# Cross-attention, causal self-attention and gated experts over latent queries

A Trainium2 kernel in raw Bass, and a series of changes to it. Each change is traced through the code, then its result is given.

Each tile handles two batches of 64 queries, and each batch walks its 1601 keys in 13 key tiles, so a tile has 26 steps. In a step TensorE forms scores in `bank`, ScalarE exponentiates them into one half of `probs`, GpSimd (VectorE for the last batch) adds them into `prob_sum`, and TensorE weighs `v_sb` into bank `O`. Between these, units for the following batch (K, V, M for maxima, X for the shift) and for the previous tile's later layers pass through a ring of five PSUM banks. TensorE raises `filled` for each unit, and its reader raises `read_act` or `read_dve`, which later waits count. A prologue prepares batch 0, and the experts run after the last tile.

## The inputs

The reference program's inputs, by name, type and shape:

~~~text
x: float32 [8, 64, 256]
ctx_1024: float32 [8, 1601, 256]
L0_xattn_Wq: float32 [256, 256]
L0_xattn_bq: float32 [256]
L0_xattn_Wk: float32 [256, 256]
L0_xattn_bk: float32 [256]
L0_xattn_Wv: float32 [256, 256]
L0_xattn_bv: float32 [256]
L0_xattn_Wo: float32 [256, 256]
L0_xattn_bo: float32 [256]
L0_attn_key: float32 [4, 512, 256]
L0_attn_value: float32 [4, 512, 256]
L0_attn_in_proj_weight: float32 [768, 256]
L0_attn_out_proj_weight: float32 [256, 256]
L0_ffn_Wg: float32 [256, 8]
L0_ffn_bg: float32 [8]
L0_ffn_W1: float32 [8, 256, 1024]
L0_ffn_b1: float32 [8, 1024]
L0_ffn_W2: float32 [8, 1024, 256]
L0_ffn_b2: float32 [8, 256]
~~~

## The kernel

This version passes the check below. Parts that the changes do not touch are left out, as marked.

~~~python
from contextlib import ExitStack
import concourse.bass as bass
from concourse import mybir
F32 = mybir.dt.float32
F32R = mybir.dt.float32r
BF16 = mybir.dt.bfloat16
ACT = mybir.ActivationFunctionType
ALU = mybir.AluOpType
AX = mybir.AxisListType
P = 128
B, Q, D = 8, 64, 256
S = 1601
H, DK = 16, 16
DC = D // P
HG = P // DK
G = H // HG
PAIRS = HG // 2
TOK = B * Q
TT = TOK // P
KT = -(-S // P)
ROWS = [min(P, S - P * k) for k in range(KT)]
CW = 402
CH = [0, 400, 800, S - CW]
NC = len(CH)
EDGE = [0] + [c + CW for c in CH]
ROW_TILES = 1
RT = P // ROW_TILES
RH = HG // ROW_TILES
E, HID = 8, 1024
HC = HID // P
EPS = 1e-5
SCALE = 0.25
FAR = -1e30
STEPS = 2 * KT
CONST_DMAS, LATE_DMAS = 2, 6
CONSTS_MADE = 4
RING = 5
TILE_LINKS = 23
K_UNITS = G * NC
PIECES = 4
PIECE = DC * HID // PIECES
K_AT = {k: [k] for k in range(K_UNITS)}
V_AT = {2: [0, 1]} | {k: [k - 1] for k in range(3, KT)}
def in_order(counts):
    return {k: range(sum(n for j, n in counts.items() if j < k), sum(n for j, n in counts.items() if j <= k))
            for k in counts}
M_PAIRS = K_UNITS * PAIRS // ROW_TILES
M_AT = in_order({1: 4, 2: 2, 3: 4, 4: 2, 5: 4, 6: 4, 7: 2, 8: 4, 9: 4, 10: 2})
SPLIT_AT = {2: (1, 3), 6: (2, 0), 8: (2, 1), 10: (2, 2)}
FIRST_K = {0: [0, 1], 1: [2, 3], 2: [4, 5], 3: [6, 7]}
FIRST_V = {1: [0], 2: [1], 3: [2, 3], 4: [4, 5], 5: [6, 7], 6: [8, 9], 7: [10], 8: [11]}
FIRST_M = in_order({1: 4, 2: 4, 3: 6, 4: 6, 5: 4, 6: 4, 7: 4})
FIRST_SPLIT = {0: [(0, 0), (0, 1)], 1: [(0, 2)], 2: [(0, 3)], 5: [(1, 0)], 7: [(1, 1)], 8: [(1, 2)]}
FIRST_STEPS = 10
SHIFT_AT = KT - 1
LAST_V_AT = 1
CHAIN_AT = {3: ["y1"], 5: ["xt1"], 6: ["qk", "v"], 8: ["s0"], 10: ["st00", "st01"], 12: ["s1"], 13: ["st10", "st11"],
            15: ["o0"], 16: ["o1"], 19: ["y2"], 21: ["xt2"], 22: ["router"], 24: ["gt"], 25: ["b2"]}
CHAIN_AT_LAST = {2: ["y1"], 4: ["xt1"], 5: ["qk", "v"], 7: ["s0"], 8: ["st00", "st01"], 10: ["s1"],
                 11: ["st10", "st11"], 12: ["o0", "o1"], 14: ["y2"], 16: ["xt2"], 17: ["router"], 19: ["gt"],
                 20: ["b2"]}
CHAIN_ALONE = {0: ["y1"], 2: ["xt1"], 3: ["qk", "v"], 5: ["s0", "s1"], 6: ["st00", "st01"], 7: ["st10", "st11"],
               8: ["o0"], 9: ["o1"], 11: ["y2"], 13: ["xt2"], 14: ["router"], 16: ["gt"], 17: ["b2"]}
SPLIT_W_AT = [5, 6, 7, 8, 9, 10, 11, 12]
FIRST_EXPERT_AT = [1, 2, 4, 7, 8, 10, 11, 12]
HALF = TT // 2
AFTER_WEIGHING = {"V", "VL"}
def both_tiles(pairs):
    return [("M", ROW_TILES * u + r) for u in pairs for r in range(ROW_TILES)]
READ_BY_ACT = {"v", "V", "VL", "X", "xt1", "qk", "st00", "st01", "st10", "st11", "xt2", "router", "gt"}
class Units:
    def __init__(self, before, batch_after, chain, own=True, after_shift=len(V_AT[SHIFT_AT])):
        chain = chain or {}
        self.chain = chain
        self.after_shift = after_shift
        self.before = before
# ... lines 77 to 87 left out
    def counts(self, n):
        a = sum(self.by_act[:n])
        return n, a, n - a
    def total(self):
        return self.counts(len(self.by_act))
    def wait_filled(self, eng, sem, n):
        eng.wait_ge(sem, self.before[0] + n + 1)
    def wait_read_act(self, eng, by_act, kind):
        n = next(n for s in range(STEPS) for n, k, _ in self.at[s] if k == kind)
        eng.wait_ge(by_act, self.before[1] + self.counts(n + 1)[1])
    def wait_shift(self, eng, by_act, bi):
        if bi == 0:
            eng.wait_ge(by_act, self.before[1] - self.after_shift)
        else:
            n = max(n for s in range(KT) for n, kind, _ in self.at[s] if kind == "X")
            eng.wait_ge(by_act, self.before[1] + self.counts(n + 1)[1])
    def wait_keys(self, eng, by_dve, bi):
        if bi == 0:
            eng.wait_ge(by_dve, self.before[2])
        else:
            n = max(n for s in range(KT) for n, kind, _ in self.at[s] if kind == "K")
            eng.wait_ge(by_dve, self.before[2] + self.counts(n + 1)[2])
    def wait_free(self, eng, by_act, by_dve, n):
        if n < RING:
            if n == 0 and not (isinstance(self.before[1], int) and self.before[1] == 0):
                eng.wait_ge(by_act, self.before[1])
                eng.wait_ge(by_dve, self.before[2])
            return
        a, d = self.counts(n - RING + 1)[1:]
        if self.by_act[n - RING]:
            eng.wait_ge(by_act, self.before[1] + a)
        else:
            eng.wait_ge(by_dve, self.before[2] + d)
def alternate(a, b):
    row = []
    while a or b:
        row += a[:1] + b[:1]
        a, b = a[1:], b[1:]
    return row
def step_units(k, own, following, chain):
    m = both_tiles(M_AT.get(k, [])) if following else []
    if following and k == SHIFT_AT:
        m = [("X", g) for g in range(G)]
    others = [("K", u) for u in K_AT.get(k, [])] if following else []
    others += [(c, 0) for c in chain]
    row = m + others
    ahead = len(m[:2])
    row += [("VL", KT - 1)] if own and k == LAST_V_AT else []
    row += [("V", u) for u in V_AT.get(k, [])] if following else []
    return ahead, row
def unit_of_max(u):
    c, rest = divmod(u, G * PAIRS)
    g, rest = divmod(rest, PAIRS)
    i, r = divmod(rest, ROW_TILES)
    width = EDGE[c + 1] - EDGE[c]
    return c, g, r * (PAIRS // ROW_TILES) + i, width + width % 2
def add(a, b, times=1):
    return tuple(x + times * y for x, y in zip(a, b))
def runs():
# ... lines 147 to 160 left out
    def middle(t):
        return Units(add(start, middle_total, t - 1), 2, CHAIN_AT)
# ... lines 163 to 165 left out
PROLOGUE, FIRST, MIDDLE, LAST, TAIL = runs()
def perceiver_kernel(nc, x, ctx_t, w_t, wg_t, biases, bo_row, bg_row, w1, b1, w2, b2, eye, masks, causal, out):
    stack = ExitStack()
    with stack:
        def sem(name):
            return stack.enter_context(nc.semaphore(name))
        def sb(name, shape, dt=F32, where=stack):
            return where.enter_context(nc.sbuf_tensor(name, shape, dt))
# ... lines 174 to 256 left out
            h_raw = sb("h_raw", [P, 2, TOK], F32, moe)
            h_hi = sb("h_hi", [P, 4, TOK], F32R, moe)
            h_lo = sb("h_lo", [P, 4, TOK], F32R, moe)
            qbd2_alone = sb("qbd2_alone", [P, G, HG, Q], F32, moe)
            shift2_alone = sb("shift2_alone", [P, G * PAIRS, P], BF16, moe)
            raw_sb = [raw_0, sb("raw_1", [P, 2, DC * HID], F32, moe)]
            w_hi = [w_hi_0, sb("w_hi_1", [P, 2, DC * HID], F32R, moe)]
            w_lo = [w_lo_0, sb("w_lo_1", [P, 2, DC * HID], F32R, moe)]
        bank = stack.enter_context(nc.psum_tensor("bank", [P, 8, 512], F32))
        UNIT, O = G, 7
        consts_in = sem("consts_in")
        late_in = sem("late_in")
        kv_weights_in = sem("kv_weights_in")
        weights_in = sem("weights_in")
        x_in = sem("x_in")
        ctx_in = [sem(f"ctx_in{i}") for i in range(2)]
        consts_made = sem("consts_made")
        exponent_made = sem("exponent_made")
        kv_weights_split = sem("kv_weights_split")
# ... lines 276 to 314 left out
        h_split = sem("h_split")
        y_chunk = sem("y_chunk")
        y_taken = sem("y_taken")
        stored = sem("stored")
        block = stack.enter_context(nc.Block())
        def chunk_of_all(e, c):
            return (e + 1) * HC + c
        def is_first(b):
            return isinstance(b, int) and b == 0
        def sum_probabilities(engine, eng, b, k, s):
            n = b * KT + k
            eng.wait_ge(exp_done, n + 1)
            if k == 0:
                if not is_first(b):
                    eng.wait_ge(denom_done, b)
                acc = zero[:, 0:1].broadcast_to([P, G * 512])
            else:
                eng.wait_ge(summed, n)
                acc = prob_sum[0:ROWS[k], :]
            engine.tensor_tensor(prob_sum[0:ROWS[k], :], probs[0:ROWS[k], s % 2, :], acc[0:ROWS[k]],
                                 ALU.add).then_inc(summed, 1)
        @block.sync
        def _(sp):
            sp.dma_start(x_all[:, :, :], x).then_inc(x_in, 16)
            def load(b, c):
                if not (is_first(b) and c < 2):
                    sp.wait_ge(ctx_lo_done, b * NC + c - 1)
                sp.dma_start(ctx_raw[:, c % 2, :, 0:EDGE[c + 1] - EDGE[c]],
                             ctx_t[b, :, :, EDGE[c]:EDGE[c + 1]]).then_inc(ctx_in[c % 2], 16)
            def load_expert(e, i):
                sp.dma_start(raw_sb[i][:, 0], w1[e]).then_inc(w_in[i], 16)
                sp.dma_start(raw_sb[i][:, 1], w2[e]).then_inc(w_in[i], 16)
            sp.dma_start(w_raw[:, :, :, :], w_t[:, 6:8]).then_inc(kv_weights_in, 16)
            sp.dma_start(ident[:, :], eye).then_inc(consts_in, 16)
            load(0, 0)
            sp.dma_start(bias_sb[:, :, :], biases).then_inc(consts_in, 16)
            load(0, 1)
            for dst, src in ((bo_sb[:, :], bo_row), (bg_sb[:, :], bg_row), (wg_sb[:, :, :], wg_t),
                             (b1_sb[:, :, :], b1), (b2_sb[:, :], b2), (causal_sb[:, :], causal)):
                sp.dma_start(dst, src).then_inc(late_in, 16)
            for c in range(2, NC):
                load(0, c)
            for c in range(NC):
                load(1, c)
            with sp.Fori(1, TT) as t:
                for bi in range(2):
                    for c in range(NC):
                        load(2 * t + bi, c)
            sp.wait_ge(scores_done, (B - 1) * KT + LAST_V_AT + 2)
            load_expert(0, 0)
            sp.wait_ge(denom_done, B)
            load_expert(1, 1)
            with sp.Fori(1, E // 2) as p:
                for i in range(2):
                    sp.wait_ge(w_split, (2 * p + i - 1) * 2 * PIECES)
                    load_expert(2 * p + i, i)
            sp.wait_ge(y_taken, E + 1)
            sp.dma_start(out, x_all[:, :, :]).then_inc(stored, 16)
            sp.wait_ge(stored, 16)
        @block.gpsimd
        def _(pool):
            nc.gpsimd.memset(zero[:, :], 0.0).then_inc(consts_made, 1)
            nc.gpsimd.memset(neg_half[:, :], -0.5).then_inc(exponent_made, 1)
            nc.gpsimd.memset(ones_bf[:, :], 1.0).then_inc(consts_made, 1)
            nc.gpsimd.memset(ones_f[:, :], 1.0).then_inc(consts_made, 1)
            pool.dma_start(mask_sb[:, :], masks).then_inc(weights_in, 16)
            pool.dma_start(w_sb[:, 0], w_t[:, 0]).then_inc(weights_in, 16)
            pool.dma_start(w_sb[:, 1:6], w_t[:, 1:6]).then_inc(weights_in, 16)
            pool.wait_ge(exponent_made, 1)
            def inverse_root(n, width=1):
                pool.wait_ge(stats_ready, n)
                nc.gpsimd.tensor_tensor(rstd[:, 0:width], var_eps[:, 0:width], neg_half[:, 0:width],
                                        ALU.pow).then_inc(rstd_ready, 1)
            inverse_root(1, TT)
            pool.wait_ge(consts_made, CONSTS_MADE)
            pool.wait_ge(rstd_ready, 1)
            def tile(t, more, chain):
                for s in range(STEPS):
                    bi, k = divmod(s, KT)
                    b = 2 * t + bi
                    if not more == bi == 1:
                        sum_probabilities(nc.gpsimd, pool, b, k, s)
                    if "y1" in chain.get(s, []):
                        inverse_root(2 * t)
                    if "y2" in chain.get(s, []):
                        inverse_root(2 * t + 1)
            tile(0, 2, {})
            with pool.Fori(1, TT - 1) as t:
                tile(t, 2, CHAIN_AT)
            tile(TT - 1, 1, CHAIN_AT_LAST)
            inverse_root(2 * TT)
            inverse_root(2 * TT + 1)
        @block.scalar
        def _(act):
            def split_hi(b, c):
                act.wait_ge(ctx_in[c % 2], 16 * (2 * b + c // 2 + 1))
                nc.scalar.activation(ctx_hi[:, :, EDGE[c]:EDGE[c + 1]], ctx_raw[:, c % 2, :, 0:EDGE[c + 1] - EDGE[c]],
                                     ACT.Copy).then_inc(ctx_hi_done, 1)
            def unit(units, n, kind, u, t, b, parity):
                if kind == "M" or kind in ("y1", "s0", "s1", "o0", "o1", "y2", "b2"):
                    return
                src = bank[:, UNIT + n % RING, :]
                units.wait_filled(act, filled, n)
                if kind == "K":
                    c, g = divmod(u, G)
                    nc.scalar.activation(k_hi[parity][:, g, EDGE[c]:EDGE[c + 1]], src[:, EDGE[c] - CH[c]:CW],
                                         ACT.Identity, bias=bias_sb[:, 1, g:g + 1]).then_inc(k_hi_done, 1)
                elif kind in ("V", "VL"):
                    nc.scalar.activation(v_sb[0:ROWS[u], u * D:u * D + D], src[0:ROWS[u], 0:D],
                                         ACT.Copy).then_inc(read_act, 1)
                elif kind == "X":
                    nc.scalar.activation(shift_rows[:, parity, u, :], src, ACT.Copy,
                                         scale=1.0 / RT).then_inc(read_act, 1)
                elif kind == "xt1":
                    nc.scalar.activation(xn_t[:, :, :].rearrange("p c n -> p (c n)"), src[:, 0:D],
                                         ACT.Copy).then_inc(read_act, 1)
                elif kind == "qk":
                    nc.scalar.activation(k2_t[:, :, :], src[:, G * P:2 * G * P].rearrange("p (g n) -> p g n", g=G),
                                         ACT.Copy)
                    nc.scalar.activation(q2_t[:, :, :], src[:, 0:G * P].rearrange("p (g n) -> p g n", g=G),
                                         ACT.Copy, scale=SCALE).then_inc(read_act, 1)
                elif kind == "v":
                    nc.scalar.activation(v2[:, :], src[:, 0:D], ACT.Copy).then_inc(read_act, 1)
                elif kind.startswith("st"):
                    bi, g = int(kind[2]), int(kind[3])
                    rows = slice(bi * Q, bi * Q + Q)
                    nc.scalar.activation(probs2[rows, g * 512:g * 512 + 512], src[rows, :], ACT.Exp)\
                        .then_inc(read_act, 1)
                elif kind == "xt2":
                    nc.scalar.activation(xn_t[:, :, :].rearrange("p c n -> p (c n)"), src[:, 0:D],
                                         ACT.Copy).then_inc(read_act, 1)
                    act.wait_ge(read_act, units.before[1] + units.counts(n + 1)[1])
                    nc.scalar.activation(xn2_hi[:, :, bass.ds(t * P, P)], xn_t[:, :, :], ACT.Copy)\
                        .then_inc(xn2_hi_done, 1)
                elif kind == "router":
                    act.wait_ge(negmax_ready, t + 1)
                    nc.scalar.activation(logits[:, :], src[:, 0:E], ACT.Exp, bias=row_max[:, :],
                                         accum_out=row_sum[:, :]).then_inc(read_act, 1)
                elif kind == "gt":
                    nc.scalar.activation(gates_t[:, :], src[0:E, 0:P], ACT.Copy).then_inc(read_act, 1)
            def step(units, s, t, b, parity):
                for late in (False, True):
                    for n, kind, u in units.at[s]:
                        if (kind in AFTER_WEIGHING) == late and not (kind == "X" and units is not PROLOGUE):
                            unit(units, n, kind, u, t, b, parity)
            def prepare(k):
                for b, c in FIRST_SPLIT.get(k, []) if k else []:
                    split_hi(b, c)
                step(PROLOGUE, k, 0, 0, 0)
            for b, c in FIRST_SPLIT[0]:
                split_hi(b, c)
            act.wait_ge(consts_in, CONST_DMAS * 16)
            act.wait_ge(consts_made, CONSTS_MADE)
            act.wait_ge(xt_psum, 1)
            nc.scalar.activation(xn_all_t[:, :, :], bank[:, 0:DC, :], ACT.Copy).then_inc(xt_ready, 1)
            prepare(0)
            act.wait_ge(q_psum, 1)
            for g in range(G):
                nc.scalar.activation(q_hi[:, :, g, :], bank[:, g, :].rearrange("p (b q) -> p b q", b=B),
# ... lines 474 to 476 left out
            def split_w(i, count, j):
                w, part = divmod(j, PIECES)
                if j == 0:
                    act.wait_ge(w_in[i], count)
                at = slice(part * PIECE, part * PIECE + PIECE)
                nc.scalar.activation(w_hi[i][:, w, at], raw_sb[i][:, w, at], ACT.Copy).then_inc(w_hi_done, 1)
            def gelu(e, c, n, at, width, wait):
                act.wait_ge(h_psum, n + 1)
                if wait:
                    act.wait_ge(h_split, n - 1)
                nc.scalar.activation(h_raw[:, c % 2, 0:width], bank[:, at, 0:width],
                                     ACT.Gelu, bias=b1_sb[:, bass.ds(e, 1), c:c + 1].rearrange("p a b -> p (a b)"))\
                    .then_inc(h_ready, 1)
            def tile(t, units, more):
                for s in range(STEPS):
                    bi, k = divmod(s, KT)
                    b = 2 * t + bi
                    n = b * KT + k
                    if k == SHIFT_AT:
                        for m, kind, u in units.at[s][:units.ahead[s]]:
                            unit(units, m, kind, u, t - 1, b + 1, (bi + 1) % 2)
                    act.wait_ge(scores_done, n + 1)
                    if not (is_first(b) and k < 2):
                        act.wait_ge(pv_done, n - 1)
                        act.wait_ge(summed, n - 1)
                    nc.scalar.activation(probs[0:ROWS[k], s % 2, :].rearrange("p (g n) -> p g n", g=G),
                                         bank[0:ROWS[k], 0:G, :], ACT.Exp,
                                         scale=SCALE).then_inc(exp_done, 1)
                    step(units, s, t - 1, b + 1, (bi + 1) % 2)
                    if more == bi == 1 and k in SPLIT_W_AT:
                        split_w(0, 32, SPLIT_W_AT.index(k))
                    if k in SPLIT_AT and (more == 2 or more > bi and SPLIT_AT[k][0] == 1):
                        split_hi(b + SPLIT_AT[k][0], SPLIT_AT[k][1])
            tile(0, FIRST, 2)
            with act.Fori(1, TT - 1) as t:
                tile(t, MIDDLE(t), 2)
            tile(TT - 1, LAST, 1)
            act.wait_ge(late_in, LATE_DMAS * 16)
            for s in range(STEPS):
                for m, kind, u in TAIL.at[s]:
                    unit(TAIL, m, kind, u, TT - 1, B, 0)
                if s in FIRST_EXPERT_AT:
                    c = FIRST_EXPERT_AT.index(s)
                    gelu(0, c, c, c % 2, HALF * P, c >= 2)
            def experts(p, more):
                for i in range(2):
                    e = 2 * p + i
                    for c in range(HC):
                        gelu(e, c, chunk_of_all(e, c), c % 4, HALF * P if is_first(p) and i == 0 else TOK, True)
                        if i == 0 or more:
                            if c == PIECES and not (is_first(p) and i == 0):
                                act.wait_ge(y_chunk, chunk_of_all(e, 0))
                            split_w((i + 1) % 2, 32 * (p + 1 + i), c)
            experts(0, True)
# ... lines 531 to 534 left out
        def _(dve):
            links = [0, 0]
            def link(ins):
                links[0] += 1
                ins.then_inc(dve_step, 1)
                dve.wait_ge(dve_step, links[1] + links[0])
            def statistics(src, at=0):
                link(nc.vector.bn_stats(stats[:, at, :], src))
                nc.vector.memset(unused[:, :], 0.0)
                link(nc.vector.bn_aggr(mean_var[:, at, :], stats[:, at, :]))
            def normalize(dst, src, n, done, at=0):
                dve.wait_ge(rstd_ready, n)
                nc.vector.tensor_scalar(dst, src, mean_var[:, at, 0:1], rstd[:, at:at + 1], ALU.subtract,
                                        ALU.mult).then_inc(done, 1)
            def split_lo(b, c):
                dve.wait_ge(ctx_hi_done, b * NC + c + 1)
                nc.vector.tensor_tensor(ctx_lo[:, :, EDGE[c]:EDGE[c + 1]], ctx_raw[:, c % 2, :, 0:EDGE[c + 1] - EDGE[c]],
                                        ctx_hi[:, :, EDGE[c]:EDGE[c + 1]].bitcast(F32),
                                        ALU.subtract).then_inc(ctx_lo_done, 1)
            def own_heads(src, read, count):
                both = src.rearrange("p (w s q) -> p w s q", w=2 * G, s=2)
                link(nc.vector.tensor_scalar(odd, both[:, :, 1, :], mask_sb[:, HG + 1:HG + 2], None, ALU.mult))
                nc.vector.scalar_tensor_tensor(out=own, in0=both[:, :, 0, :], scalar=mask_sb[:, HG:HG + 1],
                                               in1=odd, op0=ALU.mult, op1=ALU.add).then_inc(read, 1)
                dve.wait_ge(read, count)
            def divide_heads(dst, done):
                link(nc.vector.reciprocal(own[:, G:2 * G, :], own[:, G:2 * G, :]))
                nc.vector.tensor_tensor(dst, own[:, 0:G, :], own[:, G:2 * G, :], ALU.mult).then_inc(done, 1)
            def on_diagonal(dst, values, done):
                nc.vector.tensor_tensor(dst, ident[:, :].unsqueeze(1).broadcast_to([P, G * PAIRS, P]),
                                        values.unsqueeze(2).broadcast_to([P, G * PAIRS, P]), ALU.mult).then_inc(done, 1)
            def spread_own_queries(bi, dst):
                nc.vector.tensor_tensor(
                    dst[:, :, :, :], q2_t[:, :, bi * Q:bi * Q + Q].unsqueeze(2).broadcast_to([P, G, HG, Q]),
                    mask_sb[:, 0:HG].unsqueeze(1).unsqueeze(3).broadcast_to([P, G, HG, Q]),
                    ALU.mult).then_inc(qbd2_ready, 1)
            def spread_queries(b, parity):
                mask = row_mask[:, :].unsqueeze(1).unsqueeze(3).broadcast_to([P, G, RH, Q])
                for part, dst in ((q_hi, qbd_hi), (q_lo, qbd_lo)):
                    values = part[:, bass.ds(b, 1)].rearrange("p b g q -> p (b g) q").bitcast(F32)
                    ins = nc.vector.tensor_tensor(dst[:, parity], values.unsqueeze(2).broadcast_to([P, G, RH, Q]),
                                                  mask, ALU.mult)
                ins.then_inc(qbd_ready, 1)
            def unit(units, n, kind, u, t, b, parity):
                src = bank[:, UNIT + n % RING, :]
                if kind == "K":
                    c, g = divmod(u, G)
                    dve.wait_ge(k_hi_done, b * K_UNITS + u + 1)
                    nc.vector.scalar_tensor_tensor(
                        out=k_lo[parity][:, g, EDGE[c]:EDGE[c + 1]], in0=src[:, EDGE[c] - CH[c]:CW],
                        scalar=bias_sb[:, 1, g:g + 1], in1=k_hi[parity][:, g, EDGE[c]:EDGE[c + 1]].bitcast(F32),
                        op0=ALU.add, op1=ALU.subtract).then_inc(read_dve, 1)
                elif kind == "router":
                    units.wait_filled(dve, filled, n)
                    nc.vector.tensor_reduce(row_max[:, :], src[:, 0:E], AX.X, ALU.max, negate=True)\
                        .then_inc(negmax_ready, 1)
                elif kind == "xt2":
                    dve.wait_ge(xn2_hi_done, t + 1)
                    nc.vector.tensor_tensor(xn2_lo[:, :, bass.ds(t * P, P)], xn_t[:, :, :],
                                            xn2_hi[:, :, bass.ds(t * P, P)].bitcast(F32), ALU.subtract)
                if kind in READ_BY_ACT or kind == "K":
                    return
                units.wait_filled(dve, filled, n)
                if kind == "M":
                    c, g, j, width = unit_of_max(u)
                    nc.vector.tensor_reduce(maxes[:, g * PAIRS + j, c:c + 1], src[:, 0:width], AX.X,
                                            ALU.max).then_inc(read_dve, 1)
                elif kind in ("y1", "y2"):
                    x_tile = x_all[:, bass.ds(t, 1), :].rearrange("p a n -> p (a n)")
                    nc.vector.tensor_tensor(x1[:, :], src[:, 0:D], x_tile if kind == "y1" else x1[:, :],
                                            ALU.add).then_inc(read_dve, 1)
                elif kind in ("s0", "s1"):
                    nc.vector.tensor_tensor(masked[:, :, :], src.rearrange("p (n k) -> p n k", k=Q),
                                            causal_sb[:, :].unsqueeze(1).broadcast_to([P, G * PAIRS, Q]),
                                            ALU.add).then_inc(read_dve, 1)
                elif kind in ("o0", "o1"):
                    bi = int(kind[1])
                    own_heads(src, read_dve, units.before[2] + units.counts(n + 1)[2])
                    divide_heads(o2_t[:, :, bi * Q:bi * Q + Q], o2_ready)
                elif kind == "b2":
                    x_tile = x_all[:, bass.ds(t, 1), :].rearrange("p a n -> p (a n)")
                    nc.vector.tensor_tensor(x_tile, x1[:, :], src[:, 0:D], ALU.add).then_inc(read_dve, 1)
                    nc.vector.memset(unused[:, :], 0.0).then_inc(tile_done, 1)
            def after_units(units, s, *kinds):
                for n, kind, _ in units.at[s]:
# ... lines 620 to 623 left out
                    if kind in ("y1", "y2"):
                        statistics(x1[:, :])
                        nc.vector.tensor_scalar(var_eps[:, 0:1], mean_var[:, 0, 1:2], EPS, None,
                                                ALU.add).then_inc(stats_ready, 1)
                    elif kind in ("s0", "s1"):
                        link(nc.vector.tensor_reduce(neg_max2[:, :], masked[:, :, :], AX.X, ALU.max, negate=True))
                        on_diagonal((shift2_alone if units is TAIL and kind == "s1" else shift2)[:, :, :],
                                    neg_max2[:, :], shift2_ready)
            def route(units, t):
                units.wait_read_act(dve, read_act, "router")
                link(nc.vector.reciprocal(row_sum[:, :], row_sum[:, :]))
                link(nc.vector.tensor_scalar(logits[:, :], logits[:, :], row_sum[:, :], None, ALU.mult))
# ... lines 636 to 663 left out
            for t in range(TT):
                statistics(x_all[:, t, :], t)
            nc.vector.tensor_scalar(var_eps[:, :], mean_var[:, :, 1], EPS, None, ALU.add).then_inc(stats_ready, 1)
            dve.wait_ge(kv_weights_in, 16)
            for w, hi, lo in ((0, wk_hi, wk_lo), (1, wv_hi, wv_lo)):
# ... lines 669 to 675 left out
            def find_shift():
                link(nc.vector.tensor_reduce(neg_max[:, :], maxes[:, :, :], AX.X, ALU.max, negate=True))
                on_diagonal(shift[:, :, :], neg_max[:, :], shift_ready)
            def prepare(k):
                for b, c in FIRST_SPLIT.get(k, []):
                    split_lo(b, c)
                if k == FIRST_STEPS - 1:
                    dve.wait_ge(read_dve, PROLOGUE.total()[2])
                    find_shift()
                for n, kind, u in PROLOGUE.at[k]:
                    unit(PROLOGUE, n, kind, u, 0, 0, 0)
            prepare(0)
            for g in range(G):
                dve.wait_ge(q_hi_done, g + 1)
                nc.vector.scalar_tensor_tensor(
                    out=q_lo[:, :, g, :], in0=bank[:, g, :].rearrange("p (b q) -> p b q", b=B),
                    scalar=bias_sb[:, 0, g:g + 1], in1=q_hi[:, :, g, :].bitcast(F32), op0=ALU.add,
                    op1=ALU.subtract).then_inc(q_split, 1)
            dve.wait_ge(weights_in, 48)
            link(nc.vector.tensor_copy(row_mask[:, :], mask_sb[:, 0:RH]))
            dve.wait_ge(q_split, G)
            spread_queries(0, 0)
            for k in range(1, FIRST_STEPS):
                prepare(k)
            dve.wait_ge(late_in, LATE_DMAS * 16)
            nc.vector.tensor_copy(causal_bf[:, :], causal_sb[:, :])
            link(nc.vector.memset(earlier[:, :, :], 0.0))
            for e in range(1, E):
                nc.vector.memset(earlier[:, e, 0:e], 1.0)
            dve.wait_ge(bo_psum, 1)
            link(nc.vector.tensor_tensor(bo_all[:, :], bank[0:1, O, 0:D], bo_sb[:, :], ALU.add))
            def split_w(i, n, j):
                w, part = divmod(j, PIECES)
                at = slice(part * PIECE, part * PIECE + PIECE)
                dve.wait_ge(w_hi_done, n + 1)
                nc.vector.tensor_tensor(w_lo[i][:, w, at], raw_sb[i][:, w, at], w_hi[i][:, w, at].bitcast(F32),
                                        ALU.subtract).then_inc(w_split, 1)
            def tile(t, units, more, chain):
                for s in range(STEPS):
                    bi, k = divmod(s, KT)
                    b = 2 * t + bi
                    if more == bi == 1:
                        sum_probabilities(nc.vector, dve, b, k, s)
                    if k == 0 and more > bi:
                        if not is_first(b):
                            dve.wait_ge(scores_done, b * KT)
                        spread_queries(b + 1, (bi + 1) % 2)
                    if k == 1 and not is_first(b):
                        dve.wait_ge(denom_done, b)
                        at = (bi + 1) % 2 * Q
                        own_heads(bank[:, O, :], o_read, b)
                    if k == SHIFT_AT - 1 and more > bi:
                        n = max(n for j in range(s) for n, kind, _ in units.at[j] if kind == "M")
                        dve.wait_ge(read_dve, units.before[2] + units.counts(n + 1)[2])
                        find_shift()
                    for m, kind, u in units.at[s]:
                        unit(units, m, kind, u, t - 1, b + 1, (bi + 1) % 2)
                    if k == 1 and not is_first(b):
                        divide_heads(o_t[:, :, at:at + Q], o_ready)
                    after_units(units, s)
                    if chain:
                        chain_between(units, s, t - 1)
                    if k - 1 in SPLIT_AT and (more == 2 or more > bi and SPLIT_AT[k - 1][0] == 1):
                        split_lo(b + SPLIT_AT[k - 1][0], SPLIT_AT[k - 1][1])
                    if more == bi == 1 and k in SPLIT_W_AT:
                        split_w(0, SPLIT_W_AT.index(k), SPLIT_W_AT.index(k))
            tile(0, FIRST, 2, False)
            start = links[0]
            with dve.Fori(1, TT - 1) as t:
                links[0] = start
                links[1] = (t - 1) * TILE_LINKS
                tile(t, MIDDLE(t), 2, True)
            assert links[0] == start + TILE_LINKS, links[0] - start
            links[:] = [start + (TT - 2) * TILE_LINKS, 0]
            tile(TT - 1, LAST, 1, True)
            dve.wait_ge(denom_done, B)
            own_heads(bank[:, O, :], o_read, B)
            divide_heads(o_t[:, :, Q:2 * Q], o_ready)
            def gated_sum(e, first, last, at):
                for t in range(first, last):
                    ins = nc.vector.scalar_tensor_tensor(
                        out=x_all[:, t, :], in0=bank[:, at + t // 2, (t % 2) * D:(t % 2) * D + D],
                        scalar=gates[:, t, bass.ds(e, 1)], in1=x_all[:, t, :], op0=ALU.mult, op1=ALU.add)
                ins.then_inc(y_taken, 1)
            def split_h(c, n, width, wait):
                dve.wait_ge(h_ready, n + 1)
                if wait:
                    dve.wait_ge(y_chunk, n - 3)
                link(nc.vector.tensor_copy(h_hi[:, c % 4, 0:width], h_raw[:, c % 2, 0:width]))
                nc.vector.tensor_tensor(h_lo[:, c % 4, 0:width], h_raw[:, c % 2, 0:width],
                                        h_hi[:, c % 4, 0:width].bitcast(F32), ALU.subtract).then_inc(h_split, 1)
            for s in range(STEPS):
# ... lines 768 to 776 left out
                elif s == FIRST_EXPERT_AT[-1] + 3:
                    dve.wait_ge(y_chunk, HC)
                    gated_sum(0, 0, HALF, O)
            def experts(p, more):
                for i in range(2):
                    e = 2 * p + i
# ... lines 783 to 802 left out
        def _(pe):
            def split_product(dst, pairs, start=True, stop=True, **more):
                n = 0
                for (a_hi, a_lo), (b_hi, b_lo) in pairs:
                    for lhs, rhs in ((a_hi, b_hi), (a_hi, b_lo), (a_lo, b_hi)):
                        n += 1
                        last = nc.tensor.matmul(dst, lhs, rhs, start=(start and n == 1),
                                                stop=(stop and n == 3 * len(pairs)), **more)
                return last
# ... lines 812 to 819 left out
            def by_group(g, j):
                return g * PAIRS + j
            def by_row_tile(g, j):
                r, i = divmod(j, PAIRS // ROW_TILES)
                return (r * G + g) * (PAIRS // ROW_TILES) + i
            def transposes(dst):
                for c in range(DC):
                    ins = nc.tensor.transpose(dst[:, c * P:c * P + P], xn[:, c * P:c * P + P], ident[:, :])
                return ins
            def unit(units, n, kind, u, t, b, parity):
# ... lines 830 to 921 left out
                elif kind == "router":
                    units.wait_read_act(pe, read_act, "xt2")
                    for c in range(DC):
                        nc.tensor.matmul(dst[:, 0:E], xn_t[:, c, :], wg_sb[:, c, :], start=(c == 0), stop=False)
# ... lines 926 to 929 left out
                elif kind == "b2":
                    units.wait_read_act(pe, read_act, "gt")
                    ins = nc.tensor.matmul(dst[:, 0:D], gates_t[:, :], b2_sb[:, :], start=True, stop=True)
                ins.then_inc(filled, 1)
            def scores(units, b, bi, k):
# ... lines 935 to 942 left out
                for g in range(G):
                    for part in range(4):
                        for r in range(ROW_TILES):
                            at = slice(RT * r, RT * r + RT)
                            if part < 3:
                                stays = (k_hi, k_hi, k_lo)[part][bi][at, g, keys]
                                moves = (qbd_hi, qbd_lo, qbd_hi)[part][at, bi, g].rearrange("p h q -> p (h q)")
                            else:
                                stays = ones_bf[at, 0:rows]
                                moves = shift_rows[at, bi, g, r * RH * Q:(r + 1) * RH * Q]
                            ins = nc.tensor.matmul(bank[0:rows, g, :], stays, moves,
                                                   start=(part == 0), stop=(part == 3))
                ins.then_inc(scores_done, 1)
            def weigh(b, bi, k):
                n = b * KT + k
                buf = (KT * bi + k) % 2
                pe.wait_ge(exp_done, n + 1)
                if k == 0 and not is_first(b):
                    pe.wait_ge(o_read, b)
                rows = slice(0, ROWS[k])
                weigh_heads(bank[:, O, :], 0, lambda g, j: v_sb[rows, k * D + g * P + 32 * j:k * D + g * P + 32 * j + 32],
                            probs[rows, buf, :], k == 0, k == KT - 1, by_row_tile).then_inc(pv_done, 1)
            def denominators(b):
                pe.wait_ge(summed, (b + 1) * KT)
                weigh_heads(bank[:, O, :], G, lambda g, j: ones_f[:, 0:32], prob_sum[:, :], False, True,
                            by_row_tile).then_inc(denom_done, 1)
            def prepare(k):
                for n, kind, u in PROLOGUE.at[k]:
                    unit(PROLOGUE, n, kind, u, 0, 0, 0)
# ... lines 972 to 993 left out
            def tile(t, units):
                for s in range(STEPS):
                    bi, k = divmod(s, KT)
                    b = 2 * t + bi
                    if k == 2:
                        weigh(b, bi, 0)
                    for n, kind, u in units.at[s][:units.ahead[s]]:
                        unit(units, n, kind, u, t - 1, b + 1, (bi + 1) % 2)
                    scores(units, b, bi, k)
                    if k == 1 and not is_first(b):
                        denominators(b - 1)
                    for n, kind, u in units.at[s][units.ahead[s]:]:
                        if kind not in AFTER_WEIGHING:
                            unit(units, n, kind, u, t - 1, b + 1, (bi + 1) % 2)
                    if k == 0 and not is_first(b):
                        weigh(b - 1, (bi + 1) % 2, KT - 1)
                    if k >= 2:
                        weigh(b, bi, k - 1)
                    for n, kind, u in units.at[s]:
                        if kind in AFTER_WEIGHING:
                            unit(units, n, kind, u, t - 1, b + 1, (bi + 1) % 2)
            pe.wait_ge(late_in, LATE_DMAS * 16)
            tile(0, FIRST)
            with pe.Fori(1, TT - 1) as t:
                tile(t, MIDDLE(t))
            tile(TT - 1, LAST)
            weigh(B - 1, 1, KT - 1)
            denominators(B - 1)
            def hidden(i, c, at, first, last):
                w = [part[i][:, 0, :].rearrange("p (d n) -> p d n", d=DC) for part in (w_hi, w_lo)]
                cols, toks = slice(c * P, c * P + P), slice(first * P, last * P)
                split_product(bank[:, at, 0:(last - first) * P],
                              [((w[0][:, d, cols], w[1][:, d, cols]), (xn2_hi[:, d, toks], xn2_lo[:, d, toks]))
                               for d in range(DC)]).then_inc(h_psum, 1)
# ... lines 1028 to 1080 left out
def kernel(**a):
# ... lines 1082 to 1084 left out
    def t(w):
        w = np.asarray(w)
        return w.T.reshape(DC, P, -1).transpose(1, 0, 2)
# ... lines 1088 to 1109 left out
    for name, v in arrays.items():
        v = np.ascontiguousarray(v)
        feeds["in_" + name] = v
        args.append(nc.dram_tensor("in_" + name, v.shape, mybir.dt.from_np(v.dtype), kind="ExternalInput").ap())
    out = nc.dram_tensor("result", (P, TT, D), F32, kind="ExternalOutput").ap()
# ... lines 1115 to 1118 left out
~~~

## The check

Each version is built for the chip and then run in the instruction-level simulator with its race detector on. The run must end, and the outputs must be finite and agree with the reference within bounds. A version can fail by a data race (a PSUM bank conflict among them), a semaphore race, a deadlock, NaN or inf, wrong values, a read of memory that it has not written, or a refusal by the build. The simulator fills memory that was never written with NaN and refuses most reads of bytes that still belong to an earlier tile.

## Change 1, to the kernel above

~~~diff
--- before.py
+++ after.py
@@ -45,7 +45,7 @@
     return {k: range(sum(n for j, n in counts.items() if j < k), sum(n for j, n in counts.items() if j <= k))
             for k in counts}
 M_PAIRS = K_UNITS * PAIRS // ROW_TILES
-M_AT = in_order({1: 4, 2: 2, 3: 4, 4: 2, 5: 4, 6: 4, 7: 2, 8: 4, 9: 4, 10: 2})
+M_AT = in_order({1: 2, 2: 1, 3: 2, 4: 1, 5: 2, 6: 2, 7: 1, 8: 2, 9: 2, 10: 1})
 SPLIT_AT = {2: (1, 3), 6: (2, 0), 8: (2, 1), 10: (2, 2)}
 FIRST_K = {0: [0, 1], 1: [2, 3], 2: [4, 5], 3: [6, 7]}
 FIRST_V = {1: [0], 2: [1], 3: [2, 3], 4: [4, 5], 5: [6, 7], 6: [8, 9], 7: [10], 8: [11]}
@@ -131,7 +131,7 @@
     others = [("K", u) for u in K_AT.get(k, [])] if following else []
     others += [(c, 0) for c in chain]
     row = m + others
-    ahead = len(m[:2])
+    ahead = len(m[:ROW_TILES])
     row += [("VL", KT - 1)] if own and k == LAST_V_AT else []
     row += [("V", u) for u in V_AT.get(k, [])] if following else []
     return ahead, row
~~~

The change lowers the per-step counts in `M_AT` and sets `ahead` in `step_units` to at most `ROW_TILES` units, with `ROW_TILES` still 1. Two things are to be checked: whether ScalarE reads both X units of step `SHIFT_AT` into `shift_rows` and raises `read_act` for each, and whether the `maxes` that `find_shift` reads give a usable shift for the following batch.

At k = `SHIFT_AT` the row starts with `m = [("X", g) for g in range(G)]`, two units, while `len(m[:ROW_TILES])` is 1. ScalarE's `tile` takes `units.at[s][:units.ahead[s]]`, which is X 0 alone. Its later `step` passes over X 1, because `kind == "X" and units is not PROLOGUE` holds there. X 1 is neither copied into `shift_rows` nor counted in `read_act`.

The counts hide the gap. Let `read_act` stand at A before step 12 of tile 0. X 0 makes it A + 1, and the V unit of that step makes it A + 2. `wait_shift` for `bi` = 1 counts both X units and asks for A + 2, so V's increment satisfies it.

`M_AT` now totals 16, so units 0 to 15 refresh c = 0 and c = 1, while c = 2 and c = 3 keep batch 0's maxima. That shift ignores the new batch's keys from 802 on, a second fault, but it reads written values and stops nothing. Batch 1's `scores` then reads `shift_rows` at `bi` = 1, g = 1, never filled, since the prologue's X units went to parity 0.

Verdict: it reads memory that it has not written, or goes out of bounds.

Result: the version read memory that it had not written, or went out of bounds.

~~~text
RuntimeError: Attempt to read data for sbuf tensor shift_rows (id: 76) accessed memory that's uninitialized
~~~

## Change 2, to the kernel above

~~~diff
--- before.py
+++ after.py
@@ -23,7 +23,7 @@
 CH = [0, 400, 800, S - CW]
 NC = len(CH)
 EDGE = [0] + [c + CW for c in CH]
-ROW_TILES = 1
+ROW_TILES = 2
 RT = P // ROW_TILES
 RH = HG // ROW_TILES
 E, HID = 8, 1024
@@ -45,11 +45,11 @@
     return {k: range(sum(n for j, n in counts.items() if j < k), sum(n for j, n in counts.items() if j <= k))
             for k in counts}
 M_PAIRS = K_UNITS * PAIRS // ROW_TILES
-M_AT = in_order({1: 4, 2: 2, 3: 4, 4: 2, 5: 4, 6: 4, 7: 2, 8: 4, 9: 4, 10: 2})
+M_AT = in_order({1: 2, 2: 1, 3: 2, 4: 1, 5: 2, 6: 2, 7: 1, 8: 2, 9: 2, 10: 1})
 SPLIT_AT = {2: (1, 3), 6: (2, 0), 8: (2, 1), 10: (2, 2)}
 FIRST_K = {0: [0, 1], 1: [2, 3], 2: [4, 5], 3: [6, 7]}
 FIRST_V = {1: [0], 2: [1], 3: [2, 3], 4: [4, 5], 5: [6, 7], 6: [8, 9], 7: [10], 8: [11]}
-FIRST_M = in_order({1: 4, 2: 4, 3: 6, 4: 6, 5: 4, 6: 4, 7: 4})
+FIRST_M = in_order({1: 2, 2: 2, 3: 3, 4: 3, 5: 2, 6: 2, 7: 2})
 FIRST_SPLIT = {0: [(0, 0), (0, 1)], 1: [(0, 2)], 2: [(0, 3)], 5: [(1, 0)], 7: [(1, 1)], 8: [(1, 2)]}
 FIRST_STEPS = 10
 SHIFT_AT = KT - 1
@@ -131,7 +131,7 @@
     others = [("K", u) for u in K_AT.get(k, [])] if following else []
     others += [(c, 0) for c in chain]
     row = m + others
-    ahead = len(m[:2])
+    ahead = len(m[:ROW_TILES])
     row += [("VL", KT - 1)] if own and k == LAST_V_AT else []
     row += [("V", u) for u in V_AT.get(k, [])] if following else []
     return ahead, row
@@ -263,7 +263,7 @@
             w_hi = [w_hi_0, sb("w_hi_1", [P, 2, DC * HID], F32R, moe)]
             w_lo = [w_lo_0, sb("w_lo_1", [P, 2, DC * HID], F32R, moe)]
         bank = stack.enter_context(nc.psum_tensor("bank", [P, 8, 512], F32))
-        UNIT, O = G, 7
+        UNIT, O = ROW_TILES, 7
         consts_in = sem("consts_in")
         late_in = sem("late_in")
         kv_weights_in = sem("kv_weights_in")
@@ -399,7 +399,7 @@
                     if "y2" in chain.get(s, []):
                         inverse_root(2 * t + 1)
             tile(0, 2, {})
-            with pool.Fori(1, TT - 1) as t:
+            for t in range(1, TT - 1):
                 tile(t, 2, CHAIN_AT)
             tile(TT - 1, 1, CHAIN_AT_LAST)
             inverse_root(2 * TT)
@@ -453,10 +453,9 @@
                 elif kind == "gt":
                     nc.scalar.activation(gates_t[:, :], src[0:E, 0:P], ACT.Copy).then_inc(read_act, 1)
             def step(units, s, t, b, parity):
-                for late in (False, True):
-                    for n, kind, u in units.at[s]:
-                        if (kind in AFTER_WEIGHING) == late and not (kind == "X" and units is not PROLOGUE):
-                            unit(units, n, kind, u, t, b, parity)
+                for n, kind, u in units.at[s]:
+                    if not (kind == "X" and units is not PROLOGUE):
+                        unit(units, n, kind, u, t, b, parity)
             def prepare(k):
                 for b, c in FIRST_SPLIT.get(k, []) if k else []:
                     split_hi(b, c)
@@ -500,7 +499,7 @@
                         act.wait_ge(pv_done, n - 1)
                         act.wait_ge(summed, n - 1)
                     nc.scalar.activation(probs[0:ROWS[k], s % 2, :].rearrange("p (g n) -> p g n", g=G),
-                                         bank[0:ROWS[k], 0:G, :], ACT.Exp,
+                                         bank[0:ROWS[k], 0:ROW_TILES, :], ACT.Exp,
                                          scale=SCALE).then_inc(exp_done, 1)
                     step(units, s, t - 1, b + 1, (bi + 1) % 2)
                     if more == bi == 1 and k in SPLIT_W_AT:
@@ -692,7 +691,7 @@
                     scalar=bias_sb[:, 0, g:g + 1], in1=q_hi[:, :, g, :].bitcast(F32), op0=ALU.add,
                     op1=ALU.subtract).then_inc(q_split, 1)
             dve.wait_ge(weights_in, 48)
-            link(nc.vector.tensor_copy(row_mask[:, :], mask_sb[:, 0:RH]))
+            link(nc.vector.tensor_tensor(row_mask[:, :], mask_sb[:, 0:RH], mask_sb[:, RH:HG], ALU.add))
             dve.wait_ge(q_split, G)
             spread_queries(0, 0)
             for k in range(1, FIRST_STEPS):
@@ -950,7 +949,7 @@
                             else:
                                 stays = ones_bf[at, 0:rows]
                                 moves = shift_rows[at, bi, g, r * RH * Q:(r + 1) * RH * Q]
-                            ins = nc.tensor.matmul(bank[0:rows, g, :], stays, moves,
+                            ins = nc.tensor.matmul(bank[0:rows, r, g * RH * Q:(g + 1) * RH * Q], stays, moves,
                                                    start=(part == 0), stop=(part == 3))
                 ins.then_inc(scores_done, 1)
             def weigh(b, bi, k):
~~~

The change sets `ROW_TILES` to 2 with matching unit counts, score placement and `row_mask`, unrolls GpSimd's tile loop, and makes ScalarE's `step` a single pass. Two things are to be checked: whether `scores`, the Exp into `probs` and `by_row_tile` agree on where each head lies, and whether ScalarE's single-pass `step` takes units in the order in which TensorE raises `filled`.

`RT` is 64 and `RH` is 4. `scores` writes `bank[0:rows, r, g * RH * Q:(g + 1) * RH * Q]`, so head 4r + h of group g starts at column 256g + 64h of bank r. The Exp reads `bank[0:ROWS[k], 0:ROW_TILES, :]`, which puts it at 512r + 256g + 64h of `probs`. For j = 2r + i, `by_row_tile` gives pair 4r + 2g + i; at 128 columns a pair this is 512r + 256g + 128i, heads 4r + 2i and the next. Summing the halves of `mask_sb` leaves each 64-row half its own four heads. Bank r finishes g = 0 before g = 1 starts, and the Trainium skill's PSUM page says that a starting matmul clears written bits, not data. The layouts agree.

`step_units` appends VL and V after every other unit. TensorE issues the `ahead` units, the rest outside `AFTER_WEIGHING`, then V and VL, which is row order. ScalarE's single pass walks `units.at[s]` in that same order; both X units, with `ahead` at 2, were taken before the Exp. In the prologue, TensorE's `prepare` also walks `PROLOGUE.at[k]` straight through.

Verdict: it passes the check.

Result: the version passed the check.

## Change 3, on top of change 2

~~~diff
--- before.py
+++ after.py
@@ -35,7 +35,7 @@
 CONST_DMAS, LATE_DMAS = 2, 6
 CONSTS_MADE = 4
 RING = 5
-TILE_LINKS = 23
+SUM_PIECES = 4
 K_UNITS = G * NC
 PIECES = 4
 PIECE = DC * HID // PIECES
@@ -53,9 +53,11 @@
 FIRST_SPLIT = {0: [(0, 0), (0, 1)], 1: [(0, 2)], 2: [(0, 3)], 5: [(1, 0)], 7: [(1, 1)], 8: [(1, 2)]}
 FIRST_STEPS = 10
 SHIFT_AT = KT - 1
+FIND_SHIFT_AT = KT - 3
+OWN_V = {0: 11, 1: 12}
 LAST_V_AT = 1
 CHAIN_AT = {3: ["y1"], 5: ["xt1"], 6: ["qk", "v"], 8: ["s0"], 10: ["st00", "st01"], 12: ["s1"], 13: ["st10", "st11"],
-            15: ["o0"], 16: ["o1"], 19: ["y2"], 21: ["xt2"], 22: ["router"], 24: ["gt"], 25: ["b2"]}
+            15: ["o0"], 16: ["o1"], 18: ["y2"], 20: ["xt2"], 21: ["router"], 24: ["gt"], 25: ["b2"]}
 CHAIN_AT_LAST = {2: ["y1"], 4: ["xt1"], 5: ["qk", "v"], 7: ["s0"], 8: ["st00", "st01"], 10: ["s1"],
                  11: ["st10", "st11"], 12: ["o0", "o1"], 14: ["y2"], 16: ["xt2"], 17: ["router"], 19: ["gt"],
                  20: ["b2"]}
@@ -64,7 +66,6 @@
 SPLIT_W_AT = [5, 6, 7, 8, 9, 10, 11, 12]
 FIRST_EXPERT_AT = [1, 2, 4, 7, 8, 10, 11, 12]
 HALF = TT // 2
-AFTER_WEIGHING = {"V", "VL"}
 def both_tiles(pairs):
     return [("M", ROW_TILES * u + r) for u in pairs for r in range(ROW_TILES)]
 READ_BY_ACT = {"v", "V", "VL", "X", "xt1", "qk", "st00", "st01", "st10", "st11", "xt2", "router", "gt"}
@@ -132,7 +133,7 @@
     others += [(c, 0) for c in chain]
     row = m + others
     ahead = len(m[:ROW_TILES])
-    row += [("VL", KT - 1)] if own and k == LAST_V_AT else []
+    row += [("VL", OWN_V[k])] if own and k in OWN_V else []
     row += [("V", u) for u in V_AT.get(k, [])] if following else []
     return ahead, row
 def unit_of_max(u):
@@ -321,18 +322,19 @@
             return (e + 1) * HC + c
         def is_first(b):
             return isinstance(b, int) and b == 0
-        def sum_probabilities(engine, eng, b, k, s):
+        def sum_probabilities(engine, eng, b, k, s, pieces):
             n = b * KT + k
             eng.wait_ge(exp_done, n + 1)
-            if k == 0:
-                if not is_first(b):
-                    eng.wait_ge(denom_done, b)
-                acc = zero[:, 0:1].broadcast_to([P, G * 512])
-            else:
+            if k == 0 and not is_first(b):
+                eng.wait_ge(denom_done, b)
+            if k > 0:
                 eng.wait_ge(summed, n)
-                acc = prob_sum[0:ROWS[k], :]
-            engine.tensor_tensor(prob_sum[0:ROWS[k], :], probs[0:ROWS[k], s % 2, :], acc[0:ROWS[k]],
-                                 ALU.add).then_inc(summed, 1)
+            for i in range(pieces):
+                cols = slice(i * G * 512 // pieces, (i + 1) * G * 512 // pieces)
+                acc = prob_sum[0:ROWS[k], cols] if k else zero[:, 0:1].broadcast_to([P, G * 512 // pieces])
+                ins = engine.tensor_tensor(prob_sum[0:ROWS[k], cols], probs[0:ROWS[k], s % 2, cols], acc[0:ROWS[k]],
+                                           ALU.add)
+            ins.then_inc(summed, 1)
         @block.sync
         def _(sp):
             sp.dma_start(x_all[:, :, :], x).then_inc(x_in, 16)
@@ -393,7 +395,7 @@
                     bi, k = divmod(s, KT)
                     b = 2 * t + bi
                     if not more == bi == 1:
-                        sum_probabilities(nc.gpsimd, pool, b, k, s)
+                        sum_probabilities(nc.gpsimd, pool, b, k, s, SUM_PIECES)
                     if "y1" in chain.get(s, []):
                         inverse_root(2 * t)
                     if "y2" in chain.get(s, []):
@@ -507,7 +509,7 @@
                     if k in SPLIT_AT and (more == 2 or more > bi and SPLIT_AT[k][0] == 1):
                         split_hi(b + SPLIT_AT[k][0], SPLIT_AT[k][1])
             tile(0, FIRST, 2)
-            with act.Fori(1, TT - 1) as t:
+            for t in range(1, TT - 1):
                 tile(t, MIDDLE(t), 2)
             tile(TT - 1, LAST, 1)
             act.wait_ge(late_in, LATE_DMAS * 16)
@@ -714,7 +716,7 @@
                     bi, k = divmod(s, KT)
                     b = 2 * t + bi
                     if more == bi == 1:
-                        sum_probabilities(nc.vector, dve, b, k, s)
+                        sum_probabilities(nc.vector, dve, b, k, s, 1)
                     if k == 0 and more > bi:
                         if not is_first(b):
                             dve.wait_ge(scores_done, b * KT)
@@ -723,7 +725,7 @@
                         dve.wait_ge(denom_done, b)
                         at = (bi + 1) % 2 * Q
                         own_heads(bank[:, O, :], o_read, b)
-                    if k == SHIFT_AT - 1 and more > bi:
+                    if k == FIND_SHIFT_AT and more > bi:
                         n = max(n for j in range(s) for n, kind, _ in units.at[j] if kind == "M")
                         dve.wait_ge(read_dve, units.before[2] + units.counts(n + 1)[2])
                         find_shift()
@@ -739,13 +741,8 @@
                     if more == bi == 1 and k in SPLIT_W_AT:
                         split_w(0, SPLIT_W_AT.index(k), SPLIT_W_AT.index(k))
             tile(0, FIRST, 2, False)
-            start = links[0]
-            with dve.Fori(1, TT - 1) as t:
-                links[0] = start
-                links[1] = (t - 1) * TILE_LINKS
+            for t in range(1, TT - 1):
                 tile(t, MIDDLE(t), 2, True)
-            assert links[0] == start + TILE_LINKS, links[0] - start
-            links[:] = [start + (TT - 2) * TILE_LINKS, 0]
             tile(TT - 1, LAST, 1, True)
             dve.wait_ge(denom_done, B)
             own_heads(bank[:, O, :], o_read, B)
@@ -1002,18 +999,14 @@
                     if k == 1 and not is_first(b):
                         denominators(b - 1)
                     for n, kind, u in units.at[s][units.ahead[s]:]:
-                        if kind not in AFTER_WEIGHING:
-                            unit(units, n, kind, u, t - 1, b + 1, (bi + 1) % 2)
+                        unit(units, n, kind, u, t - 1, b + 1, (bi + 1) % 2)
                     if k == 0 and not is_first(b):
                         weigh(b - 1, (bi + 1) % 2, KT - 1)
                     if k >= 2:
                         weigh(b, bi, k - 1)
-                    for n, kind, u in units.at[s]:
-                        if kind in AFTER_WEIGHING:
-                            unit(units, n, kind, u, t - 1, b + 1, (bi + 1) % 2)
             pe.wait_ge(late_in, LATE_DMAS * 16)
             tile(0, FIRST)
-            with pe.Fori(1, TT - 1) as t:
+            for t in range(1, TT - 1):
                 tile(t, MIDDLE(t))
             tile(TT - 1, LAST)
             weigh(B - 1, 1, KT - 1)
~~~

The change sums probabilities in pieces, unrolls the remaining tile loops, moves `find_shift` and some chain units earlier, adds `OWN_V`, and issues V units before `weigh`. Two things are to be checked: whether `weigh` reads each `v_sb` tile before ScalarE overwrites it for the following batch, and whether `find_shift` at `FIND_SHIFT_AT` gives a usable shift from the `maxes` written by then.

`V_AT[2]` is `[0, 1]`, so step 2 of tile 0 holds V units for tiles 0 and 1 of batch 1. TensorE opens the step with `weigh(b, bi, 0)`, then issues `scores`, then the remaining units with both V units among them, and only then `weigh(b, bi, k - 1)`, which reads tile 1 of `v_sb` for batch 0. ScalarE overwrites tile 1 once `units.wait_filled(act, filled, n)` passes, and that increment comes from a matmul ahead of the read. Its wait on weighing in the step, `act.wait_ge(pv_done, n - 1)` with n = 2, asks for 1 and covers only tile 0's weighing. The Trainium skill's architecture overview says that engines run in parallel and synchronise only through semaphores, so nothing keeps ScalarE's write behind TensorE's read of tile 1.

`FIND_SHIFT_AT` is 10, and `M_AT` still has one pair in step 10, units 30 and 31. VectorE runs `find_shift` before that step's units, so 2 of the 32 columns of `maxes` hold the preceding batch's maxima. That is a second fault, but those values are written, and step 10 comes after the race in step 2.

Verdict: it fails with a data race.

Result: the version failed with a data race.

~~~text
RaceCondition: Single-core race (core 0)
WRITE(v_sb) without proper synchronization with prior op READ(v_sb) which is PE instruction #273, but this WRITE is only synchronized with PE instructions through #272.
Prior Instruction I-4318 :  PE Matmult wait:S[exp_done]>=2 out=[dt.float32@bank_set+3584:[[4096, 32], [1, 128]]] in=[dt.float32@probs_set+1024:[[2048, 128], [1, 128]], dt.float32@v_sb_set+256:[[3328, 128], [1, 32]]] start_tensor_calc=False stop_tensor_calc=False tile_size=(128, 32) tile_position=(0, 0) 
Current Instruction I-858 : ACT Activation wait:S[filled]>=67 out=[dt.float32@v_sb_set+256:[[3328, 128], [1, 256]]] in=[dt.float32@bank_set+2048:[[4096, 128], [1, 256]], 0, 1, 0] func=ActivationFunctionType.Copy  update:S[read_act]++1
~~~

## Change 4, on top of change 2

~~~diff
--- before.py
+++ after.py
@@ -399,7 +399,7 @@
                     if "y2" in chain.get(s, []):
                         inverse_root(2 * t + 1)
             tile(0, 2, {})
-            for t in range(1, TT - 1):
+            with pool.Fori(1, TT - 1) as t:
                 tile(t, 2, CHAIN_AT)
             tile(TT - 1, 1, CHAIN_AT_LAST)
             inverse_root(2 * TT)
@@ -453,9 +453,10 @@
                 elif kind == "gt":
                     nc.scalar.activation(gates_t[:, :], src[0:E, 0:P], ACT.Copy).then_inc(read_act, 1)
             def step(units, s, t, b, parity):
-                for n, kind, u in units.at[s]:
-                    if not (kind == "X" and units is not PROLOGUE):
-                        unit(units, n, kind, u, t, b, parity)
+                for late in (False, True):
+                    for n, kind, u in units.at[s]:
+                        if (kind in AFTER_WEIGHING) == late and not (kind == "X" and units is not PROLOGUE):
+                            unit(units, n, kind, u, t, b, parity)
             def prepare(k):
                 for b, c in FIRST_SPLIT.get(k, []) if k else []:
                     split_hi(b, c)
~~~

The change turns GpSimd's unrolled middle tiles back into a `pool.Fori` loop and restores ScalarE's two-pass `step`, which takes `AFTER_WEIGHING` units last. Two things are to be checked: whether the two-pass `step` takes units in the order in which TensorE raises `filled`, and whether the waits in GpSimd's `tile` reach the right counts when `t` is a loop register.

A row from `step_units` holds M or X units first, then K and the chain, then VL and V. TensorE's `tile` issues the `ahead` units, then those with `kind not in AFTER_WEIGHING`, and after `weigh` those in `AFTER_WEIGHING`, which are V and VL. ScalarE's first pass takes the kinds outside that set, and its second takes V and VL. Since these close the row, both engines follow the row's numbering, and `read_act` rises in the order that `counts` assumes. The X units are taken ahead of the Exp.

`pool.Fori(1, TT - 1)` gives t the values 1 and 2. With `b = 2 * t + bi` and `n = b * KT + k`, n runs from 26 to 51 and then from 52 to 77. `tile(0, 2, {})` leaves `summed` at 26, and each trip adds 26, so `eng.wait_ge(summed, n)` always names the preceding sum. `is_first(b)` is false for a register, so k = 0 waits for `denom_done` at b, which is 2 to 5. `inverse_root` asks `stats_ready` for 2 and 3, then 4 and 5, after the one statistics increment of the start. Every count is reached.

Verdict: it passes the check.

Result: the version passed the check.

## Change 5, on top of change 4

~~~diff
--- before.py
+++ after.py
@@ -1003,18 +1003,14 @@
                     if k == 1 and not is_first(b):
                         denominators(b - 1)
                     for n, kind, u in units.at[s][units.ahead[s]:]:
-                        if kind not in AFTER_WEIGHING:
-                            unit(units, n, kind, u, t - 1, b + 1, (bi + 1) % 2)
+                        unit(units, n, kind, u, t - 1, b + 1, (bi + 1) % 2)
                     if k == 0 and not is_first(b):
                         weigh(b - 1, (bi + 1) % 2, KT - 1)
                     if k >= 2:
                         weigh(b, bi, k - 1)
-                    for n, kind, u in units.at[s]:
-                        if kind in AFTER_WEIGHING:
-                            unit(units, n, kind, u, t - 1, b + 1, (bi + 1) % 2)
             pe.wait_ge(late_in, LATE_DMAS * 16)
             tile(0, FIRST)
-            with pe.Fori(1, TT - 1) as t:
+            for t in range(1, TT - 1):
                 tile(t, MIDDLE(t))
             tile(TT - 1, LAST)
             weigh(B - 1, 1, KT - 1)
~~~

The change makes TensorE issue V and VL units with the step's other units, ahead of `weigh`, and unrolls its loop over the middle tiles. Two things are to be checked: whether `weigh` reads each tile of `v_sb` before ScalarE overwrites it for the following batch, and whether TensorE's new unit order matches the order in which ScalarE's `step` waits on `filled`.

In tile 0, step 2, the row ends with V units for tiles 0 and 1, from `V_AT = {2: [0, 1]}`. TensorE first calls `weigh(b, bi, 0)`, later issues both V units in the loop over `units.at[s][units.ahead[s]:]`, and only after that loop reaches `weigh(b, bi, k - 1)`, which reads tile 1 of `v_sb` for batch 0. When the second V unit raises `filled`, ScalarE may write `v_sb[0:ROWS[u], u * D:u * D + D]` with u = 1. Before its Exp of this step ScalarE waited for `pv_done` at n - 1 = 1, which proves that tile 0 was weighed. The weighing of tile 1 makes `pv_done` 2, a value that ScalarE first asks for in step 3. Tile 0 is safe, and tile 1 has no order between TensorE's read and ScalarE's write.

TensorE's new order is the row's order. `step_units` adds VL and V last, so ScalarE's two passes, others first and then `AFTER_WEIGHING`, give the same sequence, and the waits on `filled` match. Unrolling t over 1 and 2 leaves the counts as they were. The write to tile 1 therefore races with batch 0's matmuls.

Verdict: it fails with a data race.

Result: the version failed with a data race.

~~~text
RaceCondition: Single-core race (core 0)
WRITE(v_sb) without proper synchronization with prior op READ(v_sb) which is PE instruction #267, but this WRITE is only synchronized with PE instructions through #266.
Prior Instruction I-4054 :  PE Matmult wait:S[exp_done]>=2 out=[dt.float32@bank_set+3584:[[4096, 32], [1, 128]]] in=[dt.float32@probs_set+1024:[[2048, 128], [1, 128]], dt.float32@v_sb_set+256:[[3328, 128], [1, 32]]] start_tensor_calc=False stop_tensor_calc=False tile_size=(128, 32) tile_position=(0, 0) 
Current Instruction I-568 : ACT Activation wait:S[filled]>=66 out=[dt.float32@v_sb_set+256:[[3328, 128], [1, 256]]] in=[dt.float32@bank_set+1536:[[4096, 128], [1, 256]], 0, 1, 0] func=ActivationFunctionType.Copy  update:S[read_act]++1
~~~
